# A change to a kernel

A Trainium2 kernel in raw Bass. Each change is traced through the code before it is run; then its result is given, and at the end why.

## The inputs

From the reference program:

~~~python
kernel_name = 'mk_adj_preln_d4_adj_r2_356be4'
~~~

The reference program's inputs, by name, type and shape:

~~~text
x: float32 [2048, 512]
adj: float32 [2048, 2048]
L0_gnn_W_seq: float32 [512, 512]
L0_gnn_a1: float32 [32]
L0_gnn_a2: float32 [32]
L0_gnn_W_out: float32 [512, 512]
L0_gnn_b_out: float32 [512]
L1_gnn_W: float32 [8, 512, 64]
L1_gnn_a1: float32 [8, 64]
L1_gnn_a2: float32 [8, 64]
L1_gnn_W1: float32 [256, 512]
L1_gnn_b1: float32 [256]
L1_gnn_W2: float32 [128, 256]
L1_gnn_b2: float32 [128]
L1_gnn_W3: float32 [256, 128]
L1_gnn_b3: float32 [256]
L1_gnn_W4: float32 [512, 256]
L1_gnn_b4: float32 [512]
L2_gnn_adj_scaling_factor: float32 []
L2_gnn_weight: float32 [512, 512]
L2_gnn_wgt_alpha: float32 []
L2_gnn_act_alpha: float32 []
L2_gnn_act_alpha2: float32 []
~~~

## The kernel

This version passes the check below. Parts that the changes do not touch are left out, as marked.

~~~python
from contextlib import ExitStack, contextmanager
import numpy as np
import concourse.bass as bass
from concourse import mybir
ALU = mybir.AluOpType
ACT = mybir.ActivationFunctionType
AXX = mybir.AxisListType.X
dt = mybir.dt
F32, F16, BF16, U8, I8, I32, FP8 = dt.float32, dt.float16, dt.bfloat16, dt.uint8, dt.int8, dt.int32, dt.float8e4
ds = bass.ds
P = 128
N, D = 2048, 512
NT = N // P
KT = D // P
CH = 4
NC = NT // CH
# ... lines 17 to 22 left out
EPS = 1e-5
# ... lines 24 to 32 left out
        self.sem, self.depth = sem, depth
# ... lines 34 to 39 left out
class Chain:
    def __init__(self, eng, sem, start=0):
        self.eng, self.sem, self.count = eng, sem, start
    def __call__(self, ins):
        ins.then_inc(self.sem, 1)
        self.count = self.count + 1
        self.eng.wait_ge(self.sem, self.count)
# ... lines 47 to 56 left out
    def sem(name):
        SEMS.append(nc.alloc_semaphore(name))
        return SEMS[-1]
    return sb, pb, sem
def prepare(nc, k):
    H = k.heads[0]
    with ExitStack() as ctx:
        sb, pb, sem = scope(nc, ctx)
# ... lines 65 to 82 left out
        stats, stats_in, ln, sd_made = (sem(f"s_{n}") for n in ("stats", "stats_in", "ln", "sd"))
# ... lines 84 to 127 left out
        def _(dve):
            def statistics(t):
                dve.wait_ge(x_in[t // CH], 16)
                dve.bn_stats(k.bn6[:, t, :], k.X[:, t, :]).then_inc(stats, 1)
# ... lines 132 to 148 left out
            def norm(c):
                chunk_norm(dve, k, c, stats, stats_in, Chain(dve, ln, CHUNK_LN * c), sd_made)
# ... lines 151 to 153 left out
            norm(0)
# ... lines 155 to 163 left out
            for t in range(NT):
# ... lines 165 to 174 left out
                if c + 1 < NC and s == 1:
                    norm(c + 1)
# ... lines 177 to 180 left out
            dve.tensor_scalar(k.ecol[:, NT:2 * NT], k.ecol[:, 0:NT], -1.0, 1.0, ALU.mult, ALU.add)
        @block.scalar
        def _(act):
            def root(c):
                cs = slice(CH * c, CH * c + CH)
                act.wait_ge(ln, CHUNK_LN * c + 1)
                act.activation(k.sd[:, cs], k.rv[:, cs], ACT.Sqrt).then_inc(sd_made, 1)
                act.wait_ge(ln, CHUNK_LN * (c + 1))
            def normed(t):
                if t % CH == 0:
                    root(t // CH)
                if t >= 2:
                    act.wait_ge(h_turned, t - 1)
                act.activation(h[t % 2][:], k.X[:, t, :], ACT.Relu, bias=k.nmr[:, t:t + 1], scale=k.rstd[:, t:t + 1]).then_inc(h_made, 1)
            def straight(t):
                act.wait_ge(adj_in[t % CH], 16 * (t // CH) + 16)
                if t >= 2:
                    act.wait_ge(a8_out[t % 2], 16 * (t // 2))
                act.activation(a8[t % 2][:], stage[t % CH][:], ACT.Copy, scale=EDGE, accum_out=k.rowcnt[:, t:t + 1]).then_inc(a8_made, 1)
            def values(t):
                act.wait_ge(v_done, t + 1)
                act.activation(k.V[:, t, :], psV[t % 2][:], ACT.Copy).then_inc(v_taken, 1)
            for t in range(2):
                normed(t)
            for t in range(NT):
                if t + 2 < NT:
                    normed(t + 2)
                straight(t)
                values(t)
        @block.tensor
        def _(pe):
            def exists(t):
                return not isinstance(t, int) or t < NT
            def before(t, lag):
                return not isinstance(t, int) or t >= lag
            def turn(t, s):
                pe.wait_ge(h_made, t + 1)
                if before(t, 1):
                    pe.wait_ge(hT_made, t)
                for f in range(KT):
                    last = pe.transpose(psT[:, f, :], h[s % 2][:, f * P:(f + 1) * P], k.ident[:])
                last.then_inc(h_turned, 1)
            def chunk(c):
                for s in range(CH):
                    t = CH * c + s
                    b = s % 2
                    if exists(t + 1):
                        turn(t + 1, s + 1)
                    pe.wait_ge(hT_made, t + 1)
                    if before(t, 2):
                        pe.wait_ge(v_taken, t - 1)
                    for f in range(KT):
                        last = pe.matmul(psV[b][:], hT[b][:, f, :], w[:, f, :], start=(f == 0), stop=(f == KT - 1))
                    last.then_inc(v_done, 1)
                    pe.wait_ge(ab_made, t + 1)
                    if before(t, 2):
                        pe.wait_ge(a_taken, t - 1)
                    for j in range(NT):
                        last = pe.transpose(ps_a[:, b, j, :], ab[b][:, j * P:(j + 1) * P], k.identb[:])
                    last.then_inc(a_turned, 1)
                    if isinstance(t, int) and t == 0:
                        pe.wait_ge(folded, 3)
                    if before(t, 1):
                        pe.wait_ge(r_taken, t)
                    for f in range(KT):
                        last = pe.matmul(psR[0:64, :], k.wab[:, 0, f, :], hT[b][:, f, :], start=(f == 0), stop=(f == KT - 1))
                    last.then_inc(r_done, 1)
            pe.wait_ge(consts, 3)
            pe.wait_ge(wl_in, 48)
            turn(0, 0)
            chunk(0)
            with pe.Fori(1, NC - 1) as c:
                chunk(c)
            chunk(NC - 1)
CHUNK_LN = 7
def chunk_norm(dve, k, c, stats, stats_in, did, sd_made, scale=None):
    cs = slice(CH * c, CH * c + CH)
    rs, nm = k.rstd[:, cs], k.nmr[:, cs]
    dve.wait_ge(stats, CH * c + CH)
    for t in range(CH * c, CH * c + CH):
        last = dve.bn_aggr(k.mv[:, t, :], k.bn6[:, t, :])
    last.then_inc(stats_in, 1)
    dve.wait_ge(stats_in, c + 1)
    did(dve.tensor_scalar(k.rv[:, cs], k.mv[:, cs, 1], EPS, None, ALU.add))
    dve.wait_ge(sd_made, c + 1)
    did(dve.reciprocal(rs, k.sd[:, cs]))
    newton(dve, did, rs, k.rv[:, cs], k.sd[:, cs])
    if scale is not None:
        did(dve.tensor_tensor(rs, rs, scale, ALU.mult))
    did(dve.scalar_tensor_tensor(nm, k.mv[:, cs, 0], -1.0, rs, ALU.mult, ALU.mult))
def fold(dve, k, i, j, prod):
    H = k.heads[i]
# ... lines 273 to 294 stand in the diff
        sb, pb, sem = scope(nc, ctx)
        w = k.w1
        h = [sb(f"ph{i}_{s}", [P, D], F32) for s in range(2)]
        hT = [sb(f"phT{i}_{s}", [P, KT, CW], F32) for s in range(2)]
        hs = sb(f"phs{i}", [P, NC, KT], F32)
        hb = sb(f"phb{i}", [P, KT, P], F32)
        psT = [pb(f"ppsT{i}_{s}", [P, KT, P]) for s in range(2)]
        psV = [pb(f"ppsV{i}_{s}", [P, D]) for s in range(2)]
        psR = [pb(f"ppsR{i}_{s}", [P, CW]) for s in range(2)]
        h_ready, v_ready, r_ready, m_ready = (sem(f"p{n}{i}") for n in ("h_ready", "v_ready", "r_ready", "m_ready"))
        s_ms = sem(f"p_ms{i}")
        t_done = sem(f"p_turned{i}")
        hT_taken, v_taken, r_taken = Ring(sem(f"p_hT{i}"), 2), Ring(sem(f"p_v{i}"), 2), Ring(sem(f"p_r{i}"), 2)
        S8 = [sb(f"S8_{s}", [P, N], U8) for s in range(CH)]
        I4 = sb("I4", [P, P], FP8)
        junk = sb("junk", [P, N], BF16)
        dsum = sb("dsum", [P, 1], F32)
        s8_in, s8_out = ([sem(f"{n}{s}") for s in range(CH)] for n in ("s8_in", "s8_out"))
        s8_sum, s8_diag, s8_deg, i4 = sem("s8_sum"), sem("s8_diag"), sem("s8_deg"), sem("i4")
        deg_moved = sem("deg_moved")
        AT = [sb(f"AT_{s}", [P, N], U8) for s in range(CH)]
        act_passed = sem(f"p_act_passed{i}")
        block = ctx.enter_context(nc.Block())
        @block.sync
        def _(sp):
            def both(c, s):
                sp.dma_start(S8[s][:], k.a8_dram[ds(CW * c + P * s, P), :]).then_inc(s8_in[s], 16)
                sp.dma_start(AT[s][:], k.at8_dram[:, ds(CH * c + s, 1), :].rearrange("p t n -> p (t n)")).then_inc(s8_in[s], 16)
            for s in range(CH):
                both(0, s)
            with sp.Fori(0, NC - 1) as c:
                for s in range(CH):
                    sp.wait_ge(s8_diag, 4 * c + (s + 1))
                    sp.dma_start(k.s8_dram[ds(CW * c + P * s, P), :], S8[s][:]).then_inc(s8_out[s], 16)
                for s in range(CH):
                    sp.wait_ge(s8_out[s], 16 * c + 16)
                    sp.wait_ge(s8_deg, 4 * c + (s + 1))
                    both(c + 1, s)
            for s in range(CH):
                sp.wait_ge(s8_diag, NT - CH + s + 1)
                sp.dma_start(k.s8_dram[N - CW + P * s:N - CW + P * (s + 1), :], S8[s][:]).then_inc(s8_out[s], 16)
            for s in range(CH):
                sp.wait_ge(s8_out[s], 16 * NC)
        @block.scalar
        def _(act):
            v_taken.fill(act)
            def norm_to(t, b):
                if not (isinstance(t, int) and t < 2):
                    act.wait_ge(t_done, t - 1)
                    passed(act, act_passed)
                act.activation(h[b][:], k.X[:, ds(t, 1), :].rearrange("p t n -> p (t n)"), ACT.Relu,
                               bias=k.nmr[:, ds(t, 1)], scale=k.rstd[:, ds(t, 1)]).then_inc(h_ready, 1)
            def values(t, b):
                act.wait_ge(v_ready, t + 1)
                act.activation(k.V[:, ds(t, 1), :].rearrange("p t n -> p (t n)"), psV[b][:], ACT.Copy).then_inc(v_taken.sem, 1)
            def degrees(t, s):
                act.wait_ge(s8_diag, t + 1)
                if not (isinstance(t, int) and t == 0):
                    act.wait_ge(deg_moved, t)
                passed(act, act_passed)
                act.activation(junk[:], S8[s][:].bitcast(FP8), ACT.Copy, accum_out=dsum[:]).then_inc(s8_deg, 1)
                act.wait_ge(s8_deg, t + 1)
                passed(act, act_passed)
                act.activation(k.deg[:, ds(t, 1)], dsum[:], ACT.Copy).then_inc(deg_moved, 1)
            def chunk(c):
                for s in range(CH):
                    t = CH * c + s
                    if not (isinstance(c, int) and c == NC - 1 and s >= 2):
                        norm_to(t + 2, s % 2)
                    if not (isinstance(c, int) and c == 0 and s == 0):
                        degrees(t - 1, (s - 1) % CH)
                    values(t, s % 2)
            for t in range(2):
                norm_to(t, t)
            for c in range(NC):
                chunk(c)
            degrees(NT - 1, CH - 1)
        @block.vector
        def _(dve):
            hT_taken.fill(dve)
# ... lines 375 to 377 left out
            def symmetric(c, s):
# ... lines 379 to 382 left out
                dve.tensor_tensor(a, a, AT[s][:].bitcast(FP8), ALU.add, saturate=False).then_inc(s8_sum, 1)
                dve.wait_ge(s8_sum, t + 1)
                dve.tensor_tensor(b, b, I4[:], ALU.add, saturate=False).then_inc(s8_diag, 1)
            def chunk(c, b):
# ... lines 387 to 397 left out
                dve.tensor_reduce(hs[:, ds(c, 1), :].rearrange("p c k -> p (c k)"), hT[b][:], AXX, ALU.add).then_inc(s_ms, 1)
# ... lines 399 to 404 left out
            dve.tensor_tensor(hs[:, 0:2, :], hs[:, 0:2, :], hs[:, 2:4, :], ALU.add).then_inc(s_ms, 1)
            dve.wait_ge(s_ms, NC + 1)
            dve.tensor_tensor(hs[:, 0, :], hs[:, 0, :], hs[:, 1, :], ALU.add).then_inc(s_ms, 1)
# ... lines 408 to 444 left out
def factors(nc, k, i):
    H = k.heads[i]
    POOL_TILES = 5
    with ExitStack() as ctx:
        sb, pb, sem = scope(nc, ctx)
# ... lines 450 to 467 left out
        def _(dve):
# ... lines 469 to 481 left out
            did = Chain(dve, s_step)
            did(dve.tensor_tensor(tb[:], psB[:], mxb[:].to_broadcast([P, NT, H]), ALU.subtract))
            did(dve.tensor_tensor(t0[:], psA[:], mxb[:].to_broadcast([P, NT, H]), ALU.add))
# ... lines 485 to 499 left out
        def _(pool):
            if i == 0:
# ... lines 502 to 504 left out
                pool.tensor_tensor(AT[:, NT - n:NT], AT[:, NT - n:NT], E.to_broadcast([P, n, N // 4]), ALU.add)
# ... lines 506 to 529 left out
def attend(nc, k, i):
# ... lines 531 to 540 left out
    with ExitStack() as ctx:
        sb, pb, sem = scope(nc, ctx)
# ... lines 543 to 554 left out
        act_cmp, dve_cmp, cut, pos_dve, pos_pool = (sem(f"{n}{i}") for n in ("act_cmp", "dve_cmp", "cut", "pos_dve", "pos_pool"))
# ... lines 556 to 621 left out
        def _(dve):
# ... lines 623 to 629 left out
            def step(n, j, h, head):
# ... lines 631 to 633 left out
                def cutting(g):
                    sl = slice(g * GT, (g + 1) * GT)
# ... lines 636 to 638 left out
                def complement(g):
                    if g not in k.comp_dve[i]:
                        return
                    sl = slice(g * GT, (g + 1) * GT)
# ... lines 643 to 666 left out
                if running(n, 2) and not k.merge_on_pool[i]:
                    out_ps.over(dve, G * (n - 2) + G - 1)
                    r = raw[u][:].rearrange("p t s l w -> p (t s) l w")
                    dve.scalar_tensor_tensor(r[:, :, 0, :], r[:, :, 1, :], 1.0 / LO, r[:, :, 0, :], ALU.mult,
                                             ALU.add).then_inc(merged, 1)
            def invert(n):
# ... lines 673 to 675 left out
                dve.reciprocal(inv[:], tot[:, :, DH:W]).then_inc(inverted, 1)
# ... lines 677 to 679 left out
        def _(pool):
# ... lines 681 to 691 left out
            def step(n, j, h, head):
                u = j % U
                v = 1 - u
                if running(n, 3):
                    prev = head - 1 - v
                    r = raw[v]
                    if k.merge_on_pool[i]:
# ... lines 699 to 703 left out
                        pool.tensor_tensor(q[:, :, 0, :], q[:, :, 0, :], q[:, :, 1, :], ALU.add).then_inc(merged, 1)
# ... lines 705 to 710 left out
                    pool.tensor_tensor(tot[:], r[:, :, 0, 0, :], r[:, :, 1, 0, :], ALU.add).then_inc(summed, 1)
                if u == 1 and running(n) and h:
                    rest(head + 1, 1 - j // 2)
                for g in k.on_pool[i]:
                    if running(n):
                        sl = slice(g * GT, (g + 1) * GT)
                        q = cg.index(g) * GT
                        pool.wait_ge(cut, G * n + g + 1)
                        pool.tensor_tensor(pos[u][:].bitcast(I32)[:, q:q + GT],
                                           k.AT8[:].bitcast(I32)[:, sl, u * HW // 4:(u + 1) * HW // 4],
                                           neg[u][:].bitcast(I32)[:, sl], ALU.add).then_inc(pos_pool, 1)
# ... lines 722 to 773 left out
def finish0(nc, k):
    with ExitStack() as ctx:
        sb, pb, sem = scope(nc, ctx)
# ... lines 777 to 786 left out
        o_copied, t_done, p_done, z_made, m_made, x_made, st_made = (
# ... lines 788 to 791 left out
        w1_in, multiplied, stats_in, ln, sd_made = (sem(f"o_{n}") for n in ("w1_in", "multiplied", "stats_in", "ln", "sd"))
# ... lines 793 to 864 left out
        def _(act):
# ... lines 866 to 871 left out
            def chunk(c, first):
                for s in range(CH):
                    t = 4 * c + s
                    act.wait_ge(t_done, t + 1)
                    if not (first and s < 2):
                        act.wait_ge(p_done, t - 1)
                    act.activation(oT[s % 2][:], psT[s % 2][:], ACT.Copy).then_inc(oT_taken.sem, 1)
                    if t >= 2:
                        expo(t - 2)
                    if c and s == 2:
                        root(c - 1)
                    if (c, s) == (1, 3):
                        act.wait_ge(wsteps, 2)
                        act.activation(sq[:], wflat, ACT.Square, accum_out=st[:, 2:3]).then_inc(wsq, 1)
                    if (c, s) == (2, 2):
                        act.wait_ge(wsteps, 3)
                        act.activation(st[:, 4:5], st[:, 3:4], ACT.Sqrt).then_inc(wroot, 1)
            def root(c):
                cs = slice(CH * c, CH * c + CH)
                act.wait_ge(ln, CHUNK_LN * c + 1)
                act.activation(k.sd[:, cs], k.rv[:, cs], ACT.Sqrt).then_inc(sd_made, 1)
            for c in range(NC):
                chunk(c, c == 0)
            for t in range(NT - 2, NT):
                expo(t)
            root(NC - 1)
        @block.vector
        def _(dve):
            dve.wait_ge(w_in, 32)
            def exponent(t):
                b = t % 2
                dve.wait_ge(p_done, t + 1)
                if t >= 2:
                    dve.wait_ge(x_made, t - 1)
                dve.tensor_tensor(z[b][:], psO[b][:], bias[:], ALU.add).then_inc(z_made, 1)
                dve.wait_ge(z_made, t + 1)
                dve.tensor_scalar(e[b][:], z[b][:], 0.0, None, ALU.min).then_inc(m_made, 1)
            def tile(t):
                b = t % 2
                e_taken.over(dve, t)
                dve.scalar_tensor_tensor(z[b][:], z[b][:], 0.0, e[b][:], ALU.max, ALU.add).then_inc(r_made, 1)
                dve.wait_ge(r_made, t + 1)
                dve.wait_ge(x_in[t // CH], 16)
                dve.scalar_tensor_tensor(k.X[:, t, :], z[b][:], -1.0, k.X[:, t, :], ALU.add, ALU.add).then_inc(x_made, 1)
                dve.wait_ge(x_made, t + 1)
                dve.bn_stats(k.bn6[:, t, :], k.X[:, t, :]).then_inc(st_made, 1)
            def norm(c):
                chunk_norm(dve, k, c, st_made, stats_in, Chain(dve, ln, CHUNK_LN * c), sd_made)
            quantise = Chain(dve, wsteps)
            exponent(0)
            def weight_sum():
                dve.wait_ge(w2_in, 16)
                dve.tensor_reduce(st[:, 0:1], wflat, AXX, ALU.add).then_inc(wsum, 1)
            def weight_centred():
                dve.wait_ge(wtot, 1)
                quantise(dve.tensor_scalar(st[:, 1:2], psW[:, 0:1], 1.0 / (D * D), None, ALU.mult))
                quantise(dve.tensor_scalar(wflat, wflat, st[:, 1:2], None, ALU.subtract))
            def weight_variance():
                dve.wait_ge(wtot, 2)
                quantise(dve.tensor_scalar(st[:, 3:4], psW[:, 1:2], 1.0 / (D * D - 1), None, ALU.mult))
            def weight_scaled():
                dve.wait_ge(wroot, 1)
                quantise(dve.reciprocal(st[:, 5:6], st[:, 4:5]))
                quantise(dve.reciprocal(st[:, 6:7], k.scal[:, 1:2]))
                quantise(dve.tensor_scalar(wflat, wflat, st[:, 5:6], st[:, 6:7], ALU.mult, ALU.mult))
                quantise(dve.tensor_scalar(wflat, wflat, 1.0, -1.0, ALU.min, ALU.max))
            def weight_rounded():
                quantise(dve.tensor_scalar(wflat, wflat, 7.0, MAGIC, ALU.mult, ALU.add))
                quantise(dve.tensor_scalar(k.wq[:].rearrange("p k n -> p (k n)"), wflat, -MAGIC, None, ALU.add))
            def folded(j):
                dve.wait_ge(multiplied, j + 1)
                fold(dve, k, 1, j, prod[j])
            weight = {(0, 1): weight_sum, (1, 0): weight_centred, (2, 0): weight_variance, (2, 1): lambda: folded(0),
                      (2, 2): weight_scaled, (2, 3): weight_rounded, (3, 1): lambda: folded(1)}
            for c in range(NC):
                for s in range(CH):
                    if CH * c + s + 1 < NT:
                        exponent(CH * c + s + 1)
                    tile(CH * c + s)
                    if c and s == 0:
                        norm(c - 1)
# ... lines 953 to 962 stand in the diff
        w1 = sb("m_w1", [P, 4, 256], F32)
        w2 = sb("w2", [P, 2, P], F32)
        w3 = sb("w3", [P, 256], F32)
        w4 = sb("w4", [P, 2, D], F32)
        b1, b2, b3 = sb("b1", [P, 2], F32), sb("b2", [P, 1], F32), sb("b3", [P, 2], F32)
        b4 = sb("b4", [P, D], F32)
        st = [sb(f"m_st{s}", [P, D], F32) for s in range(2)]
        e = [sb(f"m_e{s}", [P, D], F32) for s in range(2)]
        en = [sb(f"m_en{s}", [P, D], F32) for s in range(2)]
        eT = [sb(f"m_eT{b}", [P, KT, CW], F32) for b in range(2)]
        o1 = sb("m_o1", [P, 2, CW], F32)
        o2 = sb("m_o2", [P, CW], F32)
        o3 = sb("m_o3", [P, 2, CW], F32)
        z = sb("m_z", [P, D], F32)
        psT = [pb(f"m_psT{s}", [P, KT, P]) for s in range(2)]
        psM = [pb(f"m_psM{s}", [P, CW]) for s in range(2)]
        psO = [pb(f"m_psO{s}", [P, D]) for s in range(CH)]
# ... lines 980 to 985 stand in the diff
        STEPS = 3
        @block.sync
        def _(sp):
            for dst, src in ((w1[:], k.m_w1.rearrange("(k p) n -> p k n", p=P)), (w2[:], k.m_w2.rearrange("(k p) n -> p k n", p=P)),
                             (w3[:], k.m_w3), (w4[:], k.m_w4.rearrange("(k p) n -> p k n", p=P)), (b1[:], k.m_b1),
                             (b2[:], k.m_b2), (b3[:], k.m_b3), (b4[:], k.m_b4.unsqueeze(0).to_broadcast([P, D]))):
                sp.dma_start(dst, src).then_inc(w_in, 16)
            sp.dma_start(k.X[:], k.x1_dram[:].rearrange("(t p) n -> p t n", p=P)).then_inc(x_in, 16)
            sp.dma_start(k.AT8[:], k.at8_dram).then_inc(at8_in, 16)
            sp.wait_ge(at8_in, 16)
        @block.vector
        def _(dve):
            def exponent(t):
                did = Chain(dve, steps, STEPS * t)
                a, q = st[t % 2][:], e[t % 2][:]
                if t >= 2:
                    dve.wait_ge(en_made, t - 1)
                did(dve.tensor_scalar(a, k.V[:, t, :], k.ecol[:, NT + t:NT + t + 1], None, ALU.mult))
                did(dve.scalar_tensor_tensor(a, k.meanV[:], k.ecol[:, t:t + 1], a, ALU.mult, ALU.add))
                did(dve.tensor_scalar(q, a, 0.0, None, ALU.min))
            def encode(t):
                dve.wait_ge(e_made, t + 1)
                if t >= 2:
                    dve.wait_ge(t_done, t - 1)
                dve.scalar_tensor_tensor(en[t % 2][:], st[t % 2][:], 0.0, e[t % 2][:], ALU.max, ALU.add).then_inc(en_made, 1)
            def out(t):
                x = k.X[:, t, :]
                dve.wait_ge(p_done, t + 1)
                dve.tensor_tensor(z[:], psO[t % CH][:], b4[:], ALU.add).then_inc(z_made, 1)
                dve.wait_ge(z_made, t + 1)
# ... lines 1016 to 1021 stand in the diff
                    dve.wait_ge(x_in, 16)
                for s in range(CH + 1):
                    t = CH * c + s
                    if c < NC and s < CH:
                        exponent(t)
                    if c < NC and s:
# ... lines 1028 to 1034 stand in the diff
                act.wait_ge(steps, STEPS * (t + 1))
                act.activation(e[t % 2][:], e[t % 2][:], ACT.Exp).then_inc(e_made, 1)
            def turned(t):
# ... lines 1038 to 1043 stand in the diff
                                 (o3[:, 0, :], b3[:, 0:1]), (o3[:, 1, :], b3[:, 1:2]))[r]
                    act.wait_ge(layer, RELUS * c + r + 1)
                    act.activation(dst, psM[(r + 1) % 2][:] if r > 1 else psM[r][:], ACT.Relu, bias=bias).then_inc(relu, 1)
            for c in range(-1, NC):
                t = CH * (c + 1)
                following = c + 1 < NC
                if following:
                    expo(t)
                    expo(t + 1)
                for rs, s in (((0, 1), 0), ((2,), 1), ((3, 4), 2)):
                    if c == 0 and s == 0:
                        act.wait_ge(w_in, 128)
                    if c >= 0:
                        relus(c, rs)
                    if following:
                        turned(t + s)
                        if s < 2:
# ... lines 1061 to 1066 stand in the diff
                if t >= NT:
                    return
                pe.wait_ge(en_made, t + 1)
                if t >= 2:
                    pe.wait_ge(eT_made, t - 1)
                for f in range(KT):
                    last = pe.transpose(psT[t % 2][:, f, :], en[t % 2][:, f * P:(f + 1) * P], k.ident[:])
                last.then_inc(t_done, 1)
            for t in range(CH):
                turn(t)
            pe.wait_ge(w_in, 128)
            for c in range(NC):
                pe.wait_ge(eT_made, CH * c + CH)
                if c:
                    pe.wait_ge(relu, RELUS * c)
                for r in range(2):
                    for f in range(4):
                        last = pe.matmul(psM[r][:], w1[:, f, r * P:(r + 1) * P], eT[c % 2][:, f, :], start=(f == 0), stop=(f == 3))
                    last.then_inc(layer, 1)
                turn(CH * c + CH)
                pe.wait_ge(relu, RELUS * c + 2)
                for f in range(2):
                    last = pe.matmul(psM[1][:], w2[:, f, :], o1[:, f, :], start=(f == 0), stop=(f == 1))
                last.then_inc(layer, 1)
                turn(CH * c + CH + 1)
                pe.wait_ge(relu, RELUS * c + 3)
                for r in range(2):
                    pe.matmul(psM[r][:], w3[:, r * P:(r + 1) * P], o2[:], start=True, stop=True).then_inc(layer, 1)
                turn(CH * c + CH + 2)
                pe.wait_ge(relu, RELUS * c + 5)
                for s in range(CH):
                    t = CH * c + s
                    if c:
                        pe.wait_ge(z_made, t - 3)
                    for f in range(2):
                        last = pe.matmul(psO[s][:], o3[:, f, s * P:(s + 1) * P], w4[:, f, :], start=(f == 0), stop=(f == 1))
                    last.then_inc(p_done, 1)
                turn(CH * c + CH + 3)
def support(nc, k):
    AHEAD = 2
    with ExitStack() as ctx:
        sb, pb, sem = scope(nc, ctx)
        h = [sb(f"q_h{s}", [P, D], F32) for s in range(CH)]
        xq = [sb(f"q_x{s}", [P, D], BF16) for s in range(CH)]
        qT = [sb(f"q_T{s}", [P, KT, P], BF16) for s in range(2)]
# ... lines 1112 to 1118 stand in the diff
        block = ctx.enter_context(nc.Block())
        def chunks(eng, chunk):
            chunk(0)
            with eng.Fori(1, NC - 1) as c:
                chunk(c)
            chunk(NC - 1)
        def exists(t):
            return not isinstance(t, int) or t < NT
        def before(t, lag):
# ... lines 1128 to 1134 stand in the diff
            did(dve.tensor_scalar(sc[:, 4:5], sc[:, 2:3], 1.0 / 15, None, ALU.mult))
            did(dve.tensor_scalar(sc[:, 5:6], sc[:, 1:2], 1.0 / 7, None, ALU.mult))
            did(dve.tensor_scalar(sc[:, 6:7], sc[:, 3:4], 1.0 / 15, None, ALU.mult))
            did(dve.tensor_tensor(sc[:, 4:5], sc[:, 4:5], sc[:, 5:6], ALU.mult))
            def cap(t, s):
                dve.wait_ge(h_ready, t + 1)
                dve.tensor_scalar(h[s][:], h[s][:], sc[:, 10:11], 1.0, ALU.mult, ALU.min).then_inc(h_capped, 1)
            def integer(t, s):
                dve.wait_ge(h_rounded, t + 1)
                if before(t, CH):
                    dve.wait_ge(t_done, t - (CH - 1))
                dve.tensor_scalar(xq[s][:], h[s][:], -MAGIC, None, ALU.add).then_inc(x_ready, 1)
            def quantise(t, s):
                a = y[s % 2][:]
                did = Chain(dve, y_steps, 2 * t)
                dve.wait_ge(y_made, t + 1)
                did(dve.tensor_scalar(a, a, sc[:, 11:12], 1.0, ALU.mult, ALU.min))
                did(dve.tensor_scalar(a, a, 15.0, MAGIC, ALU.mult, ALU.add))
                dve.tensor_scalar(k.Q[:, ds(t, 1), :].rearrange("p t n -> p (t n)"), a, -MAGIC, None, ALU.add).then_inc(q_made, 1)
            def chunk(c):
                for s in range(CH):
                    t = CH * c + s
                    if before(t, 2):
                        quantise(t - 2, s)
                    if exists(t + AHEAD):
                        integer(t + AHEAD, (s + AHEAD) % CH)
                    if exists(t + AHEAD + 1):
                        cap(t + AHEAD + 1, (s + AHEAD + 1) % CH)
            for t in range(AHEAD + 1):
                cap(t, t)
            for t in range(AHEAD):
                integer(t, t)
            chunks(dve, chunk)
            for t in range(NT - 2, NT):
                quantise(t, t % CH)
        @block.gpsimd
        def _(pool):
            def chunk(c):
                for s in range(CH):
                    t = CH * c + s
                    pool.wait_ge(h_capped, t + 1)
                    passed(pool, pool_passed)
                    pool.tensor_scalar(h[s][:], h[s][:], 15.0, MAGIC, ALU.mult, ALU.add).then_inc(h_rounded, 1)
# ... lines 1178 to 1185 stand in the diff
                    passed(act, act_passed)
                act.activation(h[s][:], k.X[:, ds(t, 1), :].rearrange("p t n -> p (t n)"), ACT.Relu,
                               bias=k.nmr[:, ds(t, 1)], scale=k.rstd[:, ds(t, 1)]).then_inc(h_ready, 1)
            def turned(t, s):
                act.wait_ge(t_done, t + 1)
                if before(t, 2):
                    act.wait_ge(s_done, t - 1)
                act.activation(qT[s % 2][:], psT[s % 2][:, :, 0:P], ACT.Copy).then_inc(qT_made, 1)
            def rectified(t, s):
                act.wait_ge(s_done, t + 1)
                if before(t, 2):
                    act.wait_ge(q_made, t - 1)
                act.activation(y[s % 2][:], psS[s % 2][:], ACT.Relu, scale=k.scal[:, 4:5]).then_inc(y_made, 1)
            def chunk(c):
                for s in range(CH):
                    t = CH * c + s
                    if before(t, 2):
                        rectified(t - 2, s)
                    if exists(t + AHEAD + 1):
                        norm(t + AHEAD + 1, (s + AHEAD + 1) % CH)
                    turned(t, s)
            for t in range(AHEAD + 1):
                norm(t, t)
            act.wait_ge(s_sc, 5)
            chunks(act, chunk)
            for t in range(NT - 2, NT):
                rectified(t, t % CH)
        @block.tensor
        def _(pe):
            def turn(t, s):
                pe.wait_ge(x_ready, t + 1)
                if before(t, 2):
                    pe.wait_ge(qT_made, t - 1)
                for f in range(KT):
                    last = pe.transpose(psT[s % 2][:, f, 0:P], xq[s][:, f * P:(f + 1) * P], k.identb[:])
                last.then_inc(t_done, 1)
            def chunk(c):
                for s in range(CH):
                    t = CH * c + s
                    if exists(t + 1):
                        turn(t + 1, (s + 1) % CH)
                    pe.wait_ge(qT_made, t + 1)
                    if before(t, 2):
                        pe.wait_ge(y_made, t - 1)
                    for f in range(KT):
                        last = pe.matmul(psS[s % 2][:], qT[s % 2][:, f, :], k.wq[:, f, :], start=(f == 0), stop=(f == KT - 1))
                    last.then_inc(s_done, 1)
            turn(0, 0)
            chunks(pe, chunk)
ZS = 1024.0
YS = 32.0
def propagate(nc, k):
    with ExitStack() as ctx:
        sb, pb, sem = scope(nc, ctx)
        S8 = sb("S8", [P, NT, N], U8)
        Z = k.V[:].bitcast(F16).rearrange("p t (m n) -> p t m n", m=2)
        Y = sb("Y", [P, NT, 2, D], F16)
        col = [sb(f"col{s}", [P, NT, P], U8) for s in range(2)]
        zf = [sb(f"l_z{s}", [P, D], F32) for s in range(CH)]
        dinv, dt_, dm, fac = (sb(f"l_{n}", [P, NT], F32) for n in ("dinv", "dtmp", "dzs", "dys"))
        zero_if = sb("l_guard", [P, NT], F32)
        ps = pb("l_ps", [P, 8, BANK])
        a_in = [sem(f"l_a_in{q}") for q in range(4)]
        names = ("deg_steps", "col", "prod", "stats", "ln", "sd", "z", "zhi", "zlo", "taken")
        deg_steps, c_made, p_done, stats, ln, sd_made, z_made, z_hi, z_lo, taken = (sem(f"l_{n}") for n in names)
        s_out, root, s_scal, stats_in, pe_passed = (sem(f"l_{n}") for n in ("out", "root", "scal", "stats_in", "pe_passed"))
        block = ctx.enter_context(nc.Block())
        LNS = CHUNK_LN + 1
        @block.sync
        def _(sp):
            for q in range(4):
                sp.dma_start(S8[:, 4 * q:4 * q + 4, :], k.s8_dram[q * CW:(q + 1) * CW, :].rearrange("(t p) n -> p t n", p=P)).then_inc(a_in[q], 16)
            with sp.Fori(0, NT) as t:
                sp.wait_ge(taken, 2 * NT + t + 1)
                sp.dma_start(k.out[ds(P * t, P), :], k.X[:, ds(t, 1), :].rearrange("p t n -> p (t n)")).then_inc(s_out, 16)
            sp.wait_ge(s_out, 16 * NT)
        def flat(x, t):
            return x[:, ds(t, 1)].rearrange("p t n -> p (t n)")
        @block.gpsimd
        def _(pool):
# ... lines 1266 to 1321 left out
        def _(act):
            act.wait_ge(deg_steps, 2)
            act.activation(dt_[:], dinv[:], ACT.Sqrt).then_inc(root, 1)
            for c in range(NC):
                cs = slice(CH * c, CH * c + CH)
                act.wait_ge(ln, LNS * c + 1)
                act.activation(k.sd[:, cs], k.rv[:, cs], ACT.Sqrt).then_inc(sd_made, 1)
                act.wait_ge(ln, LNS * c + LNS)
                for s in range(CH):
# ... lines 1331 to 1333 left out
                    act.activation(zf[s][:], k.X[:, t, :], ACT.Relu, bias=k.nmr[:, t:t + 1], scale=k.rstd[:, t:t + 1]).then_inc(z_made, 1)
                    act.activation(Z[:, t, 0, :], k.X[:, t, :], ACT.Relu, bias=k.nmr[:, t:t + 1], scale=k.rstd[:, t:t + 1]).then_inc(z_hi, 1)
# ... lines 1336 to 1340 left out
        def _(dve):
            did = Chain(dve, deg_steps)
            did(dve.tensor_scalar(dinv[:], k.deg[:], 0.25, 1e-30, ALU.mult, ALU.max))
            did(dve.tensor_scalar(zero_if[:], k.deg[:], 0.0, None, ALU.is_gt))
            dve.wait_ge(root, 1)
            did(dve.tensor_copy(k.deg[:], dinv[:]))
            did(dve.reciprocal(dinv[:], dt_[:]))
            newton(dve, did, dinv[:], k.deg[:], dt_[:])
# ... lines 1349 to 1351 left out
            s_fac = Chain(dve, s_scal)
            s_fac(dve.tensor_scalar(k.scal[:, 7:8], k.scal[:, 8:9], 0.5, k.scal[:, 0:1], ALU.mult, ALU.mult))
            s_fac(dve.tensor_tensor(k.scal[:, 7:8], k.scal[:, 7:8], k.scal[:, 6:7], ALU.mult))
            def residual(t):
                dve.wait_ge(p_done, t + 1)
                dve.scalar_tensor_tensor(k.X[:, t, :], ps[:, t % 8, :], k.scal[:, 7:8], k.X[:, t, :], ALU.mult, ALU.add).then_inc(taken, 1)
                dve.wait_ge(taken, t + 1)
                dve.bn_stats(k.bn6[:, t, :], k.X[:, t, :]).then_inc(stats, 1)
            def norm(c):
                chunk_norm(dve, k, c, stats, stats_in, Chain(dve, ln, LNS * c), sd_made, dm[:, CH * c:CH * c + CH])
# ... lines 1362 to 1365 left out
            for c in range(NC):
# ... lines 1367 to 1371 left out
                norm(c)
# ... lines 1373 to 1381 left out
            with every(dve, 0, NT, 2) as t:
                for s in range(2):
                    x = flat(k.X, t + s)
                    dve.wait_ge(p_done, 2 * NT + t + (s + 1))
                    dve.scalar_tensor_tensor(x, ps[:, s, :], 0.5 / YS, x, ALU.mult, ALU.add).then_inc(taken, 1)
# ... lines 1387 to 1390 left out
def program(nc, args, out):
# ... lines 1392 to 1412 left out
    with ExitStack() as ctx:
        sb, pb, sem = scope(nc, ctx)
# ... lines 1415 to 1423 left out
        k.bn6 = sb("bn6", [P, NT, 6], F32)
        k.mv = sb("mv", [P, NT, 2], F32)
        k.rv, k.sd, k.rstd, k.nmr = (sb(n, [P, NT], F32) for n in ("rv", "sd", "rstd", "nmr"))
# ... lines 1427 to 1476 left out
~~~

## The check

Each version is built for the chip and then run in the instruction-level simulator with its race detector on. The run must end, and the outputs must be finite and agree with the reference within bounds. A version can fail by a data race, a semaphore race, a deadlock, NaN or inf, wrong values, a read of memory that it has not written, or a refusal by the build. The simulator fills memory that was never written with NaN and refuses most reads of bytes that still belong to an earlier tile.

## Change 1, to the kernel above

~~~diff
--- before.py
+++ after.py
@@ -273,22 +273,11 @@
     for f in range(KT):
         last = dve.tensor_reduce(k.wab[:, i, f, 32 * j:32 * j + H], prod[:, f, :].rearrange("p (h d) -> p h d", h=H), AXX, ALU.add)
     return last
-def ln_finish(k, act, dve, s_var, s_sd, did=None):
-    if act is not None:
-        act.wait_ge(s_var, 1)
-        act.activation(k.sd[:], k.rv[:], ACT.Sqrt).then_inc(s_sd, 1)
-        return
-    dve.tensor_scalar(k.rv[:], k.mv[:, :, 1], EPS, None, ALU.add).then_inc(s_var, 1)
-    dve.wait_ge(s_sd, 1)
-    did(dve.reciprocal(k.rstd[:], k.sd[:]))
-    newton(dve, did, k.rstd[:], k.rv[:], k.sd[:])
-    did(dve.scalar_tensor_tensor(k.nmr[:], k.mv[:, :, 0], -1.0, k.rstd[:], ALU.mult, ALU.mult))
 def newton(dve, did, r, v, tmp):
     did(dve.tensor_tensor(tmp, r, r, ALU.mult))
     did(dve.tensor_tensor(tmp, tmp, v, ALU.mult))
     did(dve.tensor_scalar(tmp, tmp, -0.5, 1.5, ALU.mult, ALU.add))
     did(dve.tensor_tensor(r, r, tmp, ALU.mult))
-LN_STEPS = 6
 def project(nc, k, i):
     H = k.heads[i]
     with ExitStack() as ctx:
@@ -953,10 +942,6 @@
                     if (c, s) in weight:
                         weight[c, s]()
             norm(NC - 1)
-def aggregate(dve, k, st_made):
-    dve.wait_ge(st_made, NT)
-    for t in range(NT):
-        dve.bn_aggr(k.mv[:, t, :], k.bn6[:, t, :])
 def finish1(nc, k):
     with ExitStack() as ctx:
         sb, pb, sem = scope(nc, ctx)
@@ -980,6 +965,7 @@
         w_in, x_in, st_made, x_made = sem("m_w_in"), sem("m_x_in"), sem("m_stats"), sem("m_x")
         steps, e_made, en_made, t_done = sem("m_steps"), sem("m_exp"), sem("m_enc"), sem("m_turned")
         layer, relu, p_done, z_made = sem("m_layer"), sem("m_relu"), sem("m_product"), sem("m_z")
+        stats_in, ln, sd_made = sem("m_stats_in"), sem("m_ln"), sem("m_sd")
         eT_made, at8_in = sem("m_eT_made"), sem("m_at8_in")
         block = ctx.enter_context(nc.Block())
         RELUS = 5
@@ -1016,6 +1002,8 @@
                 dve.tensor_tensor(x, x, z[:], ALU.add).then_inc(x_made, 1)
                 dve.wait_ge(x_made, t + 1)
                 dve.bn_stats(k.bn6[:, t, :], x).then_inc(st_made, 1)
+            def norm(c):
+                chunk_norm(dve, k, c, st_made, stats_in, Chain(dve, ln, CHUNK_LN * c), sd_made)
             for c in range(NC + 2):
                 if c == 2:
                     dve.wait_ge(w_in, 128)
@@ -1028,7 +1016,9 @@
                         encode(t - 1)
                     if c >= 2 and s:
                         out(t - 1 - 2 * CH)
-            aggregate(dve, k, st_made)
+                    if c >= 3 and s == 1:
+                        norm(c - 3)
+            norm(NC - 1)
         @block.scalar
         def _(act):
             def expo(t):
@@ -1038,6 +1028,10 @@
                 s = t % CH
                 act.wait_ge(t_done, t + 1)
                 act.activation(eT[t // CH % 2][:, :, s * P:(s + 1) * P], psT[s % 2][:], ACT.Copy, bias=-1.0).then_inc(eT_made, 1)
+            def root(c):
+                cs = slice(CH * c, CH * c + CH)
+                act.wait_ge(ln, CHUNK_LN * c + 1)
+                act.activation(k.sd[:, cs], k.rv[:, cs], ACT.Sqrt).then_inc(sd_made, 1)
             def relus(c, rs):
                 for r in rs:
                     dst, bias = ((o1[:, 0, :], b1[:, 0:1]), (o1[:, 1, :], b1[:, 1:2]), (o2[:], b2[:]),
@@ -1061,6 +1055,10 @@
                             expo(t + s + 2)
                 if following:
                     turned(t + 3)
+                if c >= 2:
+                    root(c - 2)
+            for c in range(NC - 2, NC):
+                root(c)
         @block.tensor
         def _(pe):
             def turn(t):
@@ -1112,7 +1110,7 @@
         y = [sb(f"q_y{s}", [P, D], F32) for s in range(2)]
         psT = [pb(f"q_psT{s}", [P, KT, 2 * P], BF16) for s in range(2)]
         psS = [pb(f"q_psS{s}", [P, D]) for s in range(2)]
-        s_var, s_sd, s_ln, s_sc = sem("q_var"), sem("q_sd"), sem("q_ln"), sem("q_scalars")
+        s_sc = sem("q_scalars")
         h_ready, h_capped, h_rounded, x_ready, t_done, s_done, y_made, y_steps, q_made = (
             sem(f"q_{n}") for n in ("h", "h_capped", "h_rounded", "x", "turned", "support", "y", "y_steps", "made"))
         qT_made, pool_passed, act_passed = sem("q_T_made"), sem("q_pool_passed"), sem("q_act_passed")
@@ -1128,7 +1126,6 @@
             return not isinstance(t, int) or t >= lag
         @block.vector
         def _(dve):
-            ln_finish(k, None, dve, s_var, s_sd, Chain(dve, s_ln))
             did = Chain(dve, s_sc)
             sc = k.scal
             did(dve.reciprocal(sc[:, 8:12], sc[:, 0:4]))
@@ -1178,8 +1175,6 @@
             chunks(pool, chunk)
         @block.scalar
         def _(act):
-            ln_finish(k, act, None, s_var, s_sd)
-            act.wait_ge(s_ln, LN_STEPS)
             def norm(t, s):
                 if before(t, CH):
                     act.wait_ge(x_ready, t - (CH - 1))
~~~

### Trace

1. The hunks, in order.
- `ln_finish` and `LN_STEPS` are removed (whole-tensor `k.rv`, `k.sd`, `k.rstd`, `k.nmr`).
- `aggregate` is removed (wait on `st_made`, 16 `bn_aggr` into `k.mv`).
- `finish1` gains semaphores `stats_in`, `ln`, `sd_made`.
- DVE in `finish1` gains `norm(c)`, calling `chunk_norm` with `Chain(dve, ln, CHUNK_LN * c)`.
- The DVE loop calls `norm(c - 3)` at `c >= 3 and s == 1`, and `norm(NC - 1)` at the end.
- ACT gains `root(c)`, a `Sqrt` from `k.rv[:, cs]` into `k.sd[:, cs]`.
- ACT calls `root(c - 2)` for `c >= 2`, then `root(2)`, `root(3)`.
- `support` loses `s_var`, `s_sd`, `s_ln`, both `ln_finish` calls and `act.wait_ge(s_ln, LN_STEPS)`.

2. Sizes. `NT = 16`, `NC = 4`, `CH = 4`. DVE runs `c = 0..5`, `s = 0..4`; ACT runs `c = -1..3`. Three semaphores are added and three removed; no buffer is added.

3. Does each `norm` find its statistics issued? `out(t - 1 - 2 * CH)` with `t = 4c + s` gives out(0..3) at c=2, out(4..7) at c=3, out(8..11) at c=4, out(12..15) at c=5.
- norm(0) follows out(4) at (3,1): needs `st_made >= 4`, five issued.
- norm(1) follows out(8) at (4,1): needs 8, nine issued.
- norm(2) follows out(12) at (5,1): needs 12, thirteen issued.
- norm(3) follows out(15): needs 16, sixteen issued.
Each chunk is normed once, in order 0..3, so `stats_in` reaches `c + 1` in chunk c. Only DVE increments `st_made`, and each `bn_stats` has `dve.wait_ge(x_made, t + 1)` in front of it.

4. Does the `ln` count match `CHUNK_LN = 7`? The `did` calls with `scale=None`: `rv` (1), `reciprocal` (1), `newton` (4), `nm` (1), total 7. Chunk c moves `ln` from 7c to 7c+7. `root(c)` waits for 1, 8, 15, 22, which are the `rv` writes. After that write DVE stands at `dve.wait_ge(sd_made, c + 1)`, so `ln` cannot pass 7c+1 before root(c) completes; one increment alone meets each wait. ACT calls root(0) at c=2, root(1) at c=3, then root(2), root(3): `sd_made` reaches 1..4 in chunk order.

5. Is there a cycle at norm(0)? DVE stops at (3,1) for root(0). At c=3 the printed order is `exponent(12)`, `exponent(13)`, `encode(12)`, `out(4)`, norm(0), so `steps = 42`, `en_made = 13`, `z_made = 5`. `exponent(14)` comes only at (3,2), behind norm(0). ACT reaches root(0) at the end of its trip c=2, where `t = CH * (c + 1) = 12` and `following` is true. That trip runs:
- `expo(12)`, `expo(13)`: `steps >= 39`, `42`. Met.
- s=0: `relus(2, (0, 1))`, `turned(12)`, then `expo(t + s + 2)` = expo(14).
- expo(14) does `act.wait_ge(steps, STEPS * (t + 1))` = `steps >= 45`.
`steps` is 42 and only DVE raises it. `exponent(14)` would bring 45, but DVE issues it after `dve.wait_ge(sd_made, 1)` in norm(0). `sd_made` is raised only by root(0), which stands in the ACT stream after expo(14), expo(15) and turned(15). The ACT sequencer cannot pass the wait.

6. Checking the indices of step 5 against the printed text. The DVE loop: `if c < NC and s < CH: exponent(t)`, `if c < NC and s: encode(t - 1)`, `if c >= 2 and s: out(...)`, `if c >= 3 and s == 1: norm(c - 3)`. With `NC = 4`, c=3 still satisfies `c < NC`, so tiles 12..15 are encoded in the same trip as norm(0). At s=0: exponent(12), `steps` 36 to 39. At s=1: exponent(13), 39 to 42, then encode(12), out(4), norm(0). The ACT placement: `if c >= 2: root(c - 2)` has the same indentation as `if following: turned(t + 3)` and follows it, inside `for c in range(-1, NC)`. At c=2, `following = 3 < 4`. So root(0) is behind `turned(15)`, which needs `t_done >= 16`, which needs `en_made >= 16` from encode(15) at (3,4). The cycle holds twice over: DVE waits on `sd_made >= 1`, ACT waits on `steps >= 45`, and nobody else increments either. It does not depend on timing.

7. Does the run reach that point cleanly? `finish1` is unchanged up to (3,1). out(4) needs `p_done >= 5`: PE chunk 1 outputs need `relu >= 10` from ACT trip c=1 and `z_made >= 1`, with turn(10) needing `en_made >= 11`; all are issued earlier. Then norm(0) issues four `bn_aggr` reading `k.bn6[:, 0..3]` behind `st_made >= 4`, and the `rv` write behind `dve.wait_ge(stats_in, 1)`. The Trainium skill, page "PSUM — Partial Sum Buffer", states that VectorE queues are strict FIFO, so the increment on the last `bn_aggr` covers the earlier three. The page "VectorE: DVE Perf Modes" warns that a same-engine read-after-write needs a semaphore; `stats_in` is that semaphore. Earlier users of `k.mv`, `k.rv` are in earlier blocks; the lines that join blocks are left out. Within this block no other engine touches `k.mv` or `k.rv` before root(0), and root(0) is never reached.

8. Where the others stop. PE: chunk 2 layer one, `turn(12)` with `en_made >= 13`, then `pe.wait_ge(relu, 12)` is met by relus(2,(0,1)), layer two runs, and `turn(13)` waits for `en_made >= 14`, which encode(13) at (3,2) never gives. SP ends after `at8_in`. DVE, ACT and PE stay blocked at waits of their own.

9. Operands. The new instructions are f32 SBUF slices `[128, 4]` from partition 0: `tensor_scalar`, `reciprocal`, `tensor_tensor`, `scalar_tensor_tensor` on DVE, `Sqrt` on ACT. No PSUM operand, no narrow dtype, both SBUF inputs start in one quadrant. The name `root` is local to the ACT function, `norm` to the DVE function; `ln` clashes with no printed name in `finish1`. Nothing printed gives the build a reason to refuse them.

10. The later chunks, briefly. norm(1) at (4,1) waits for root(1) at the end of ACT c=3, which needs relus(3): those need `eT_made >= 16` and PE passing chunk 2 outputs with `z_made >= 8`; out(7) at (3,4) would give that. norm(2) and norm(3) pair with the tail roots, which wait on `ln` only. These would close if norm(0) were passed.

11. Removed blocks in `support`. Waits that go: `s_var`, `s_sd`, the `s_ln` chain, `act.wait_ge(s_ln, LN_STEPS)`. ACT's `norm` would read `k.rstd`, `k.nmr` written in `finish1`, ordered by the join between blocks, whose lines are left out. No printed line still uses the removed names. This code lies after the blocked point.

12. Weighing. One fault is certain on every schedule: DVE in norm(0) at `dve.wait_ge(sd_made, c + 1)` with `sd_made = 0`, and ACT in expo(14) at `steps >= 45` with `steps = 42`, root(0) queued behind it. The accesses ahead of it are closed by `st_made` and `stats_in`, and the read of `k.rstd` in `support` is never reached. The forecast is a deadlock in `finish1`.

Verdict before the run: it deadlocks (chance of passing: 2 in 100).

### Result

The version deadlocked.

~~~text
DeadlockException: Deadlock detected!
simulate(): machine quiescent with 23 timeline(s) still parked — deadlock:
  core 0 I-8332: parked on SemWait { wait: SyncWait { sync_type: semaphore, id: 114, ant_name: Some("m_sd"), wait_mode: sem_ge_imm, wait_value: Some(1), wait_reg: None }, receive_overhead_ns: 7 }
  core 0 I-8578: parked on SemWait { wait: SyncWait { sync_type: semaphore, id: 104, ant_name: Some("m_steps"), wait_mode: sem_ge_imm, wait_value: Some(45), wait_reg: None }, receive_overhead_ns: 8 }
[cut]
~~~

## Trying a fix

Step 5 found this cycle. `m_sd` at least 1 is DVE's wait in norm(0); `m_steps` at least 45 is ACT's expo(14), ahead of root(0). The remaining message is cut. DVE must issue exponent(14) through encode(15) and out(7) before norm(0).

~~~diff
--- before.py
+++ after.py
@@ -1017,5 +1017,5 @@
                     if c >= 2 and s:
                         out(t - 1 - 2 * CH)
-                    if c >= 3 and s == 1:
+                    if c >= 3 and s == CH:
                         norm(c - 3)
             norm(NC - 1)
~~~

At (3,4), encode(15) and out(7) precede norm(0), so ACT can pass turned(15) and PE has `z_made` at 8. At (4,4), out(11) precedes norm(1); root(1) then needs only relus(3), already supplied. The tail roots serve norm(2) and norm(3). The `ln` arithmetic stays 7 per chunk, with no new buffer or semaphore. The remaining risk is a hidden fault in `support`, whose ordering rests on the likely block join. Chance of passing: 90 in 100.

The patched version passed the check.

The run confirms that the cycle is gone; the patched version was not run on a chip. The patch cures it, but `norm(0)` loses its place ahead of `out(5)` to `out(7)`. The same line also moves `norm(1)` behind `out(9)` to `out(11)` and `norm(2)` behind `out(13)` to `out(15)`, which the cycle did not call for. "DVE must issue" holds only while `root(0)` stays after `turned(15)`; `root` could move instead. "needs only relus(3)" is false: `root(1)` also waits for `ln` 8, which the `rv` write of `norm(1)` brings. The block join was guessed from left-out lines.

## Why change 1 failed

The rule comes from the code: a wait blocks its engine's stream, so the increment that it needs must not sit behind a wait which only later work of the blocked engine can satisfy, directly or through another engine. Before the change `aggregate` ran after all of the pipeline and waited only on DVE's own count, and the `Sqrt` round trip stood in `support`. The waits are explicit semaphore counts, so a chip would hang as well (not run).

The trace in hindsight. The forecast was right, and step 5 decided it. Step 6 is right but loosely worded: "The cycle holds twice over" is followed by one cycle; the second blocker, `turned(15)`, is real but is never reached. It matters for a repair that leaves `root` where it is: the patched version puts `norm(0)` behind encode(15) as well as exponent(14). Step 6 left out that `turned(15)` needs out(7) too: PE issues `turn(15)` only after the products of chunk 2, the last of which waits for `z_made >= 8`. Step 10's "out(7) at (3,4) would give that" is right for `z_made >= 8`. Steps 7 and 11 rested on the left-out lines that join blocks; the patched version leaves `support` as the change made it, so its reads of `k.rstd` and `k.nmr` without `s_ln` pass in the simulator. Step 8's PE stop at `turn(13)` follows from the code but is not in the printed part of the message.

To carry over. When a round trip between two engines (DVE waits for an ACT `Sqrt`) is inserted into an existing pipeline, list every wait that stands before the answering instruction in the other engine's stream and check that each can be met without any work that the asking engine issues after it blocks; follow the waits through third engines as well.
